# A change to a kernel

A Trainium2 kernel in raw Bass. Each change is traced through the code before it is run; then its result is given, and at the end why.

## The inputs

From the reference program:

~~~python
kernel_name = 'mk_adaln_attn_ffn_d1_seqx_r8_9f5fc6'
~~~

The reference program's inputs, by name, type and shape:

~~~text
x: float32 [8, 128, 128]
itok_B_0_2: int32 [8]
itok_B_0_8: int32 [8]
L0_cond_expert_wi: float32 [4, 128, 512]
L0_cond_expert_wo: float32 [4, 512, 128]
L0_cond_share_wi: float32 [3, 128, 512]
L0_cond_share_wo: float32 [3, 512, 128]
L0_cond_gate_vecs: float32 [3, 4]
L0_cond_gate_w1: float32 [512, 128]
L0_cond_gate_w2: float32 [128, 4]
L0_attn_Wq: float32 [128, 1024]
L0_attn_Wk: float32 [128, 1024]
L0_attn_Wv: float32 [128, 1024]
L0_attn_Wo: float32 [1024, 128]
L0_attn_bo: float32 [128]
L0_cond2_W1: float32 [10, 128, 32]
L0_cond2_b1: float32 [10, 32]
L0_cond2_W2: float32 [10, 32, 128]
L0_cond2_b2: float32 [10, 128]
L0_cond2_gamma: float32 [10, 128]
L0_cond2_beta: float32 [10, 128]
L0_ffn_ln1_w: float32 [128]
L0_ffn_c_attn_w: float32 [128, 384]
L0_ffn_c_proj_w: float32 [128, 128]
L0_ffn_ln2_w: float32 [128]
L0_ffn_router_w: float32 [128, 8]
L0_ffn_w1: float32 [128, 2048]
L0_ffn_w2: float32 [2048, 128]
~~~

## The kernel

This version passes the check below. Parts that the changes do not touch are left out, as marked.

~~~python
from contextlib import ExitStack
import concourse.bass as bass
from concourse import mybir
F32 = mybir.dt.float32
BF16 = mybir.dt.bfloat16
I32 = mybir.dt.int32
ALU = mybir.AluOpType
ACT = mybir.ActivationFunctionType
AX = mybir.AxisListType
P = 128
B = 8
D = 128
H = 16
HG = 4
NG = H // HG
NEG = -1.0e30
EPS = 1e-5
def build_program(nc, x, itype, ilang, exp_wi, exp_wo, sh_wi, sh_wo, gate_vecs, gate_w1, gate_w2,
                  wq, wk, wv, wo, bo, ad_w1, ad_b1, ad_w2, ad_b2, ad_gamma, ad_beta,
                  ln1_w, c_attn, c_proj, ln2_w, router_w, moe_w1, moe_w2, out):
    NT, E = gate_vecs.shape[0], exp_wi.shape[0]
    NS, FS = sh_wi.shape[0], sh_wi.shape[2]
    FC = FS // P
    A = ad_w1.shape[2]
    NE = router_w.shape[1]
    MC = moe_w1.shape[1] // NE // P
    DH1 = wq.shape[1] // H
    DH2 = D // H
    NCH = wq.shape[1] // P
    GB = 4
    GM = 2
    NP = 3
    with ExitStack() as ctx:
        def sb(name, shape, dt=F32):
            return ctx.enter_context(nc.sbuf_tensor(name, shape, dt))
        def sem(name):
            return ctx.enter_context(nc.semaphore(name))
        bank = [ctx.enter_context(nc.psum_tensor(f"bank{i}", [P, 512], F32)) for i in range(8)]
# ... lines 39 to 46 left out
        wq_s = sb("wq_s", [P, H * DH1])
        wk_s = sb("wk_s", [P, H * DH1])
        wv_s = sb("wv_s", [P, H * DH1])
        wo_s = sb("wo_s", [P, NCH, D])
# ... lines 51 to 66 left out
        ident = sb("ident", [P, P])
# ... lines 68 to 73 left out
        xbo = x_all
# ... lines 75 to 79 left out
        x2 = sb("x2", [P, B, D])
# ... lines 81 to 101 left out
        oT1 = sb("oT1", [P, NCH, P])
# ... lines 103 to 105 left out
        x3, xn, xg, yn, y_s, u2, zn, z_s = (eT[:, i] for i in range(B))
# ... lines 107 to 111 left out
        yT = sb("yT", [P, P])
# ... lines 113 to 117 left out
        q2_dram = [nc.dram_tensor(f"q2_dram{b}", [P, NP, P], BF16).ap() for b in range(B)]
        k2_dram = [nc.dram_tensor(f"k2_dram{b}", [NP, P, NP, P], BF16).ap() for b in range(B)]
# ... lines 120 to 133 left out
        ld_gate, ld_qkv, ld_wo, ld_ffn, ld_moe = sem("ld_gate"), sem("ld_qkv"), sem("ld_wo"), sem("ld_ffn"), sem("ld_moe")
# ... lines 135 to 141 left out
        shared_out, expert_out = sem("shared_out"), sem("expert_out")
        gate_mm, gate_relu, gate_q, gate_shift, gate_exp = (sem("gate_mm"), sem("gate_relu"), sem("gate_q"),
                                                            sem("gate_shift"), sem("gate_exp"))
        combined = sem("combined")
        proj_done, qv_evac, k_evac = sem("proj_done"), sem("qv_evac"), sem("k_evac")
        scores, negmax_done, exp_done, rinv_done, norm_done, pT_psum, pT_done, pv_done = (
            [sem(f"{name}{t}") for t in (1, 2)]
            for name in ("scores", "negmax_done", "exp_done", "rinv_done", "norm_done", "pT_psum", "pT_done", "pv_done"))
        oT_done, wo_done, x2_done = sem("oT_done"), sem("wo_done"), sem("x2_done")
        f1_mm, x2T_done, hA_done, x2b_done = sem("f1_mm"), sem("x2T_done"), sem("hA_done"), sem("x2b_done")
        var_done, rstd_done, y_done, yT_done = sem("var_done"), sem("rstd_done"), sem("y_done"), sem("yT_done")
# ... lines 153 to 155 left out
        oT2_done, out2_psum, u2_done, varz_done, rstdz_done = (sem("oT2_done"), sem("out2_psum"), sem("u2_done"),
                                                               sem("varz_done"), sem("rstdz_done"))
# ... lines 158 to 172 left out
        b_proj, b_adapt, b_score, b_probT, b_out1, b_out2 = bank[0], bank[1], bank[2:4], bank[4:6], bank[6], bank[7]
# ... lines 174 to 185 left out
        def at_step(s):
            return [e if 0 <= e < B else None for e in (s + 1, s, s - 1, s - 2, s - 4, s - 5, s - 6)]
        def hidden_bank(n):
            return bank[n % 4] if n < group_uses else (b_score[1], b_probT[1])[n % 2]
        def shared_bank(si):
            return bank[4 + si % 2] if si < NS else b_out2
        def picked_bank(b):
            return bank[6] if b < GB else b_adapt
# ... lines 194 to 200 left out
        def score2_bank(m):
            return b_score[1 if m < both_from else m % 2]
        def moe_bank(k):
            return b_proj if k < NE else (b_proj, b_adapt)[k % 2]
# ... lines 205 to 207 left out
        def hidden_moe(n):
            return (b_probT[0], b_score[0] if n < 4 else b_out1)[n % 2]
        def relu_sem(n):
            return relu_act if n % 2 == 0 else relu_dve
        def v2_heads(tile):
            per_group = tile[:, :].rearrange("p (g w) -> p g w", g=NG)[:, :, 0:P]
            return per_group.rearrange("p g (j c) -> p g j c", j=HG)[:, :, :, 0:DH2]
        block = ctx.enter_context(nc.Block())
        @block.sync
        def _(sp):
# ... lines 218 to 224 left out
            def load_experts(b):
                t = sp.value_load(idx[0:1, b:b + 1], min_val=0, max_val=E - 2)
                if b >= 3:
                    sp.wait_ge(down_done, picked_job[b - 3] + 1)
                sp.dma_start(ewi[b % 3][:, :, :], exp_wi[bass.ds(t, 2)].rearrange("e d f -> d e f")).then_inc(ld_exp[b % 3], 16)
                sp.dma_start(ewo[b % 3][:, :, :, :],
                             exp_wo[bass.ds(t, 2)].rearrange("e (c p) d -> p e c d", p=P)).then_inc(ld_exp[b % 3], 16)
            def load_adapter(b):
                n = sp.value_load(idx[0:1, B + b:B + b + 1], min_val=0, max_val=ad_w1.shape[0] - 1)
                s = b % 2
                if b >= 2:
                    sp.wait_ge(u_done, b - 1)
                row = lambda w: w[bass.ds(n, 1), :]
                sp.dma_start(aw1[s][:, :], ad_w1[bass.ds(n, 1)].rearrange("n h a -> (n h) a")).then_inc(ld_ad[s], 16)
                sp.dma_start(aw2[s][:, :], ad_w2[bass.ds(n, 1)].rearrange("n a h -> (n a) h")).then_inc(ld_ad[s], 16)
                sp.dma_start(ab1[s][:, :], row(ad_b1).rearrange("n a -> a n")).then_inc(ld_ad[s], 16)
                sp.dma_start(ab2[s][:, :], row(ad_b2).broadcast_to([P, D])).then_inc(ld_ad[s], 16)
                sp.dma_start(agam[s][:, :], row(ad_gamma).broadcast_to([P, D])).then_inc(ld_ad[s], 16)
                sp.dma_start(abet[s][:, :], row(ad_beta).broadcast_to([P, D])).then_inc(ld_ad[s], 16)
# ... lines 244 to 251 left out
            sp.dma_start(gw2[:, :], gate_w2).then_inc(ld_gate, 16)
            sp.dma_start(wq_s[:, :], wq).then_inc(ld_qkv, 16)
            sp.dma_start(wk_s[:, :], wk).then_inc(ld_qkv, 16)
            sp.dma_start(wv_s[:, :], wv).then_inc(ld_qkv, 16)
            load_experts(3)
            sp.dma_start(wo_s[:, :, :], wo.rearrange("(c p) d -> p c d", p=P)).then_inc(ld_wo, 16)
            for b in range(4, B):
                load_experts(b)
# ... lines 260 to 295 left out
        def _(pool):
            g = nc.gpsimd
            steps = [0]
            def link(ins):
                steps[0] += 1
                ins.then_inc(pool_chain, 1)
                pool.wait_ge(pool_chain, steps[0])
# ... lines 303 to 305 left out
            pool.wait_ge(id_done, 1)
            g.tensor_copy(ident_bf[:, :], ident[:, :]).then_inc(const_done, 1)
            g.memset(ones[:, :], 1.0).then_inc(const_done, 1)
            g.memset(minus_half[:, :], -0.5).then_inc(const_done, 1)
# ... lines 310 to 319 left out
            pool.wait_ge(ld_xb, 16)
            pool.wait_ge(ld_wo, 32)
            pool.wait_ge(xT_psum, B)
            g.tensor_tensor(xbo[:, :, :], x_all[:, :, :], bo_bc[:, :].unsqueeze(1).broadcast_to([P, B, D]),
                            ALU.add).then_inc(xbo_done, 1)
            def normalise(t, b, gr_):
                heads = slice(gr_ * HG, (gr_ + 1) * HG)
                part = prob[t][b % 2][:, heads, :]
                pool.wait_ge(rinv_done[t], NG * b + gr_ + 1)
                g.tensor_tensor(part, part, rinv[t][b % 2][:, heads].unsqueeze(2).broadcast_to([P, HG, P]),
                                ALU.mult).then_inc(norm_done[t], 1)
            def power(k, ready, count, done):
                pool.wait_ge(ready, count)
                g.tensor_tensor(rstd[:, k:k + 1], veps[:, k:k + 1], minus_half[:, :], ALU.pow).then_inc(done, 1)
            def split(a):
                q_and_k = pieces[a % 2][:, 0:2 * NP, :].rearrange("p (c i) t -> p c i t", c=2)
                pool.wait_ge(qk_done, a + 1)
                if a >= 2:
                    pool.wait_ge(pack_out, 64 * (a - 1))
                link(g.tensor_copy(q_and_k[:, :, 0, :], qk2[a % 2][:, :, :]))
                link(g.tensor_tensor(residue[:, :, :], qk2[a % 2][:, :, :], q_and_k[:, :, 0, :], ALU.subtract))
                link(g.tensor_copy(q_and_k[:, :, 1, :], residue[:, :, :]))
                g.tensor_tensor(q_and_k[:, :, 2, :], residue[:, :, :], q_and_k[:, :, 1, :], ALU.subtract).then_inc(split_done, 1)
                g.tensor_copy(pieces[a % 2][:, 2 * NP:3 * NP - 1, :],
                              pieces[a % 2][:, NP:2 * NP - 1, :]).then_inc(split_done, 1)
            for step in range(n_steps):
# ... lines 346 to 349 left out
                if a is not None:
                    pool.wait_ge(x2_done, a + 1)
                    pool.wait_ge(ld_ad[a % 2], 96 * (a // 2 + 1))
                    if a >= 1:
                        pool.wait_ge(var_done, 2 * a - 1)
                    g.tensor_tensor(x2b[:, :], x2[:, a, :], ab2[a % 2][:, :], ALU.add).then_inc(x2b_done, 1)
                for gr_ in range(NG):
                    if n1 is not None:
# ... lines 358 to 364 left out
                if c2 is not None:
                    power(2, varz_done, c2 + 1, rstdz_done)
                    g.tensor_tensor(acc[:, c2, :], u2[:, :], x2[:, c2, :], ALU.add).then_inc(acc_init, 1)
        @block.tensor
        def _(pe):
            mm = nc.tensor.matmul
            pe.wait_ge(id_done, 1)
            for b in range(B):
                pe.wait_ge(ld_x if b < GB else ld_xb, 16)
                nc.tensor.transpose(bank[6 + b // GB][:, (b % GB) * P:(b % GB + 1) * P], x_all[:, b, :],
                                    ident[:, :]).then_inc(xT_psum, 1)
            def up(k):
                job = jobs[k]
# ... lines 378 to 385 left out
                for j in range(uses[k]):
# ... lines 387 to 391 left out
                    elif n >= 4:
                        pe.wait_ge(relu_sem(n), (n - (4 if n < group_uses else 2)) // 2 + 1)
                    if job[0] == "shared":
                        last = mm(hidden_bank(n)[:, :], swi[:, i, j * P:(j + 1) * P],
# ... lines 396 to 401 left out
            def down(k):
                job = jobs[k]
                if job[0] == "shared":
                    _, grp, i = job
                    si = grp * NS + i
                    if si >= 2:
                        pe.wait_ge(shared_out, si - 1 if si < NS else si)
                    for c in range(FC):
                        n = first_use[k] + c
# ... lines 411 to 413 left out
                else:
                    b = job[1]
                    if b:
                        pe.wait_ge(expert_out, b)
                    else:
                        pe.wait_ge(xT_done, 2)
# ... lines 420 to 427 left out
            def gate_in(grp):
                entries = slice(grp * GB, (grp + 1) * GB)
                pe.wait_ge(ld_gate, 32)
                pe.wait_ge(shared_out, NS * (grp + 1))
                pe.wait_ge(expert_out, GB * (grp + 1))
                pe.wait_ge(xT_done, 2)
                parts = [eT[:, entries, 0]] + [sT[:, i, entries, 0] for i in range(NS)]
                for j, part in enumerate(parts):
                    last = mm(gate_bank[grp][:, 0:GB], gw1[:, j, :], part, start=(j == 0), stop=(j == NS))
                last.then_inc(gate_mm, 1)
            def gate_out(grp):
                pe.wait_ge(gate_q, grp + 1)
                pe.wait_ge(const_done, 4 + NE)
                mm(gate_bank[grp][:, GB:GB + GB * 4], ones[:, :], gq[:, :, :], start=True, stop=True).then_inc(gate_mm, 1)
            for k in range(group_jobs):
                up(k)
                if k:
                    down(k - 1)
            down(group_jobs - 1)
            gate_in(0)
            up(group_jobs)
            gate_out(0)
            up(group_jobs + 1)
            down(group_jobs)
            def project(b, j):
                pe.wait_ge(ld_qkv, 48)
                pe.wait_ge(combined, b + 1)
                if j == 0 and b:
                    pe.wait_ge(qv_evac, 4 * b)
                elif j in (1, 2):
                    pe.wait_ge(qv_evac, 4 * b + j)
                elif j in (3, 4):
                    pe.wait_ge(k_evac, 2 * b + j - 2)
                elif j == 5:
                    pe.wait_ge(qv_evac, 4 * b + 3)
                half = j % 2
                if j < 4:
                    w = wq_s if j < 2 else wk_s
                    for c in range(4):
                        ch = 4 * half + c
                        last = mm(b_proj[:, c * P:(c + 1) * P], w[:, ch * P:(ch + 1) * P], cT[:, b, :],
                                  start=True, stop=True)
                else:
                    last = mm(b_proj[:, :], cT[:, b, :], wv_s[:, half * 512:(half + 1) * 512], start=True, stop=True)
                last.then_inc(proj_done, 1)
            def free_scores(t, m):
                if m:
                    pe.wait_ge(exp_done[t], m)
            def score1(b, g):
                free_scores(0, b * NG + g)
                pe.wait_ge(qv_evac, 4 * b + 1 + g // 2)
                pe.wait_ge(k_evac, 2 * b + 1 + g // 2)
                for c in range(2):
                    ch = 2 * g + c
                    last = mm(b_score[0][:, c * 256:(c + 1) * 256], q1[b % 2][:, ch, :],
                              k1[b % 2][:, ch, :, :], start=True, stop=True)
                last.then_inc(scores[0], 1)
            def transpose_probs(t, b, g):
                m = b * NG + g
                pe.wait_ge(norm_done[t], m + 1)
                if m:
                    pe.wait_ge(pT_done[t], m)
                if t == 0 and m == (B - 1) * NG:
                    pe.wait_ge(gelu_done, 3)
                for h in range(HG):
                    last = nc.tensor.transpose(b_probT[t][:, h * P:(h + 1) * P],
                                               prob[t][b % 2][:, g * HG + h, :], ident[:, :])
                last.then_inc(pT_psum[t], 1)
            def values1(b, g):
                m = b * NG + g
                if g == 0 and b:
                    pe.wait_ge(x2_done, b)
                if g == 2:
                    pe.wait_ge(oT_done, 2 * b + 1)
                pe.wait_ge(qv_evac, 4 * b + 4)
                pe.wait_ge(pT_done[0], m + 1)
                for h in range(HG):
                    head = g * HG + h
                    ch, odd = divmod(head, 2)
                    last = mm(b_out1[odd * DH1:(odd + 1) * DH1, (ch % 4) * P:(ch % 4 + 1) * P],
                              v1[b % 2][:, head * DH1:(head + 1) * DH1], probT[0][m % 2][:, h, :],
                              start=True, stop=True)
                last.then_inc(pv_done[0], 1)
            def output1(b):
                pe.wait_ge(ld_wo, 32)
                pe.wait_ge(oT_done, 2 * b + 2)
                for c in range(NCH):
                    last = mm(b_out1[:, 0:D], oT1[:, c, :], wo_s[:, c, :], start=(c == 0), stop=(c == NCH - 1))
                last.then_inc(wo_done, 1)
            def adapter_transpose(a):
                pe.wait_ge(x2_done, a + 1)
                if a:
                    pe.wait_ge(qk_done, a)
                    pe.wait_ge(v_done, a)
                nc.tensor.transpose(b_adapt[:, 0:P], x2[:, a, :], ident[:, :]).then_inc(f1_mm, 1)
            def adapter_in(a):
                pe.wait_ge(ld_ad[a % 2], 96 * (a // 2 + 1))
                pe.wait_ge(x2T_done, a + 1)
                mm(b_adapt[0:A, 128:256], aw1[a % 2][:, :], x2T[:, :], start=True, stop=True).then_inc(f1_mm, 1)
            def adapter_out(a):
                pe.wait_ge(hA_done, a + 1)
                mm(b_adapt[:, 256:384], hA[:, :], aw2[a % 2][:, :], start=True, stop=True).then_inc(f1_mm, 1)
            def y_transpose(a):
                pe.wait_ge(y_done, a + 1)
                nc.tensor.transpose(b_adapt[:, 384:512], y_s[:, :], ident[:, :]).then_inc(f1_mm, 1)
            def project2(a):
                pe.wait_ge(ca_done, 1)
                pe.wait_ge(yT_done, a + 1)
                mm(b_adapt[:, 0:P], ca_s[:, 0:D], yT[:, :], start=True, stop=True)
                mm(b_adapt[:, P:2 * P], ca_s[:, D:2 * D], yT[:, :], start=True, stop=True)
                mm(b_adapt[:, 2 * P:3 * P], yT[:, :], ca_s[:, 2 * D:3 * D], start=True, stop=True).then_inc(f1_mm, 1)
            def score2(b, g):
                m = b * NG + g
                if m < both_from:
                    free_scores(1, m)
                elif m == both_from:
                    pe.wait_ge(gelu_done, 4)
                else:
                    pe.wait_ge(exp_done[1], m - 1)
                into = score2_bank(m)
                pe.wait_ge(ld_pack[b % 2], 96 * (b // 2 + 1))
                mm(into[:, :], ident_bf[:, :], causal[:, :, :], start=True, stop=False)
                for j in range(HG):
                    head = NG * j + g
                    last = mm(into[:, j * P:(j + 1) * P], q2p[b % 2][:, head, :], k2p[b % 2][:, head, :],
                              start=False, stop=(j == HG - 1))
                last.then_inc(scores[1], 1)
            def values2(b, g):
                m = b * NG + g
                if g == 0 and b:
                    pe.wait_ge(u2_done, b)
                pe.wait_ge(v_done, b + 1)
                pe.wait_ge(pT_done[1], m + 1)
                for j in range(HG):
                    cols = slice(32 * j, 32 * (j + 1))
                    last = mm(b_out2[cols, 0:P], v2[b % 4][:, g * P + 32 * j:g * P + 32 * (j + 1)],
                              probT[1][m % 2][:, j, :], start=(g == 0), stop=(g == NG - 1))
                last.then_inc(pv_done[1], 1)
            def output2(b):
                pe.wait_ge(oT2_done, b + 1)
                if b:
                    pe.wait_ge(zT_done, b)
                if b and b % GM == 0:
                    pe.wait_ge(lg_done, b // GM)
                mm(b_out2[:, 128:256], oT2[:, :], cp_s[:, :], start=True, stop=True).then_inc(out2_psum, 1)
            def z_transpose(b):
                pe.wait_ge(z_done, b + 1)
                if b + 1 < B:
                    pe.wait_ge(oT2_done, b + 2)
                nc.tensor.transpose(b_out2[:, 256:384], z_s[:, :], ident[:, :]).then_inc(zT_psum, 1)
            def router(grp):
                pe.wait_ge(zT_done, GM * (grp + 1))
                for bb in range(GM):
                    last = mm(b_out2[:, 384 + bb * NE:384 + (bb + 1) * NE], zT[:, grp * GM + bb, :], rw_s[:, :],
                              start=True, stop=True)
                last.then_inc(lg_psum, 1)
            def moe_in(n):
                g, e = divmod(n, NE)
                if n == 0:
                    pe.wait_ge(ld_moe, 32)
                    pe.wait_ge(pT_done[0], (B - 1) * NG)
                elif n == 1:
                    pe.wait_ge(exp_done[0], B * NG)
                elif n == 4:
                    pe.wait_ge(pT_done[0], B * NG)
                elif n == 5:
                    pe.wait_ge(x2_done, B)
                if e == 0:
                    pe.wait_ge(zT_done, GM * (g + 1))
                if n >= 2:
                    pe.wait_ge(gelu_done, n - 1)
                for c in range(MC):
                    last = mm(hidden_moe(n)[:, c * GM * P:(c + 1) * GM * P], mw1[:, (e * MC + c) * P:(e * MC + c + 1) * P],
                              zT[:, g * GM:(g + 1) * GM, :], start=True, stop=True)
                last.then_inc(moe_up, 1)
            def moe_out(k):
                e = k % NE
                if k == 0:
                    pe.wait_ge(qv_evac, 4 * B)
                elif k <= NE:
                    pe.wait_ge(moe_acc, k)
                elif k == NE + 1:
                    pe.wait_ge(qk_done, B)
                    pe.wait_ge(v_done, B)
                else:
                    pe.wait_ge(moe_acc, k - 1)
                pe.wait_ge(gelu_done, k + 1)
                for bb in range(GM):
                    for c in range(MC):
                        last = mm(moe_bank(k)[:, bb * P:(bb + 1) * P],
                                  hM[k % 4][:, (c * GM + bb) * P:(c * GM + bb + 1) * P], mw2[:, e * MC + c, :],
                                  start=(c == 0), stop=(c == MC - 1))
# ... lines 620 to 626 left out
            def moe(step, place):
                for n in chunks_at.get((step, place), ()):
                    moe_in(n)
                for k in units_at.get((step, place), ()):
                    moe_out(k)
            for step in range(n_steps):
# ... lines 633 to 635 left out
                for g in range(NG):
# ... lines 637 to 641 left out
                    if a is not None and g == 0:
                        adapter_transpose(a)
                    if pn is not None:
                        project(pn, g)
                    if c1 is not None and g:
                        values1(c1, g - 1)
                    if slot in up_in_slot:
                        up(up_in_slot[slot])
                    if slot in down_in_slot:
                        down(down_in_slot[slot])
                    if step == 2 and g == 0:
                        gate_out(1)
                    if c2 is not None:
                        transpose_probs(1, c2, g)
                    if n2 is not None:
                        score2(n2, g)
                    if a is not None and g == 0:
                        adapter_in(a)
                    if a is not None and g == 1:
                        adapter_out(a)
                    if c2 is not None and g:
                        values2(c2, g - 1)
                    moe(step, g)
                if c1 is not None:
                    values1(c1, NG - 1)
                if c2 is not None:
                    values2(c2, NG - 1)
                if pn is not None:
                    project(pn, 4)
                if a is not None:
                    y_transpose(a)
                if c1 is not None:
                    output1(c1)
                moe(step, "a")
                if r is not None:
                    z_transpose(r)
                if a is not None:
                    project2(a)
                if pn is not None:
                    project(pn, 5)
                moe(step, "b")
                if r is not None and r % GM == GM - 1:
                    router(r // GM)
                moe(step, "c")
                if c2 is not None:
                    output2(c2)
                moe(step, "d")
            moe_in(last_group)
            for k in range(last_group, n_units):
                if k + 1 < n_units:
                    moe_in(k + 1)
                moe_out(k)
        @block.scalar
        def _(act):
            a_ = nc.scalar.activation
            act.dma_start(idx_bc[:, :], itype.rearrange("(o b) -> o b", o=1).broadcast_to([P, B])).then_inc(ld_bc, 16)
            act.dma_start(gv[:, :, :], gate_vecs.rearrange("(o t) e -> o t e", o=1).broadcast_to([P, NT, E])).then_inc(ld_bc, 16)
            act.dma_start(bo_bc[:, :], bo.rearrange("(o d) -> o d", o=1).broadcast_to([P, D])).then_inc(ld_wo, 16)
            act.wait_ge(gv_done, 1)
            a_(gv[:, :, :], gv[:, :, :], ACT.Exp, scale=10.0).then_inc(gv_exp, 1)
            def relu(n):
                act.wait_ge(up_done, n + 1)
                if n >= 8:
                    act.wait_ge(down_done, job_of[n - 8] + 1)
                a_(hid[n % 8][:, :], hidden_bank(n)[:, :], ACT.Relu).then_inc(relu_act, 1)
            def shared_evac(k):
                _, grp, i = jobs[k]
                act.wait_ge(down_done, k + 1)
                a_(sT[:, i, grp * GB:(grp + 1) * GB, :], shared_bank(grp * NS + i)[:, :],
                   ACT.Copy).then_inc(shared_out, 1)
            def gate_relu_of(grp):
                act.wait_ge(gate_mm, 2 * grp + 1)
                if grp:
                    act.wait_ge(gate_q, grp)
                a_(gr[:, :], gate_bank[grp][:, 0:GB], ACT.Relu).then_inc(gate_relu, 1)
            def gate_exp_of(grp):
                part = slice(grp * GB, (grp + 1) * GB)
                act.wait_ge(gate_shift, grp + 1)
                a_(gl[:, part, :], gl[:, part, :], ACT.Exp).then_inc(gate_exp, 1)
            def relus(k):
                for n in range(first_use[k], first_use[k] + uses[k]):
                    if n % 2 == 0:
                        relu(n)
            def job_out(k):
                if jobs[k][0] == "shared":
                    shared_evac(k)
# ... lines 728 to 737 left out
            def exponentials(t, b, g):
                m = b * NG + g
                act.wait_ge(negmax_done[t], m + 1)
                if m >= 2 * NG:
                    act.wait_ge(pT_psum[t], m - 2 * NG + 1)
                for h in range(HG):
                    head = g * HG + h
                    shown = (score2_bank(m) if t else b_score[0])[:, h * P:(h + 1) * P]
                    last = a_(prob[t][b % 2][:, head, :], shown, ACT.Exp,
                              bias=negmax[t][b % 2][:, head:head + 1], accum_out=rowsum[t][b % 2][:, head:head + 1])
                last.then_inc(exp_done[t], 1)
            def evac_probs(t, b, g):
                m = b * NG + g
                act.wait_ge(pT_psum[t], m + 1)
                if m >= 2:
                    act.wait_ge(pv_done[t], m - 1)
                a_(probT[t][m % 2][:, :, :], b_probT[t][:, :], ACT.Copy).then_inc(pT_done[t], 1)
            def evac_q(b, half):
                act.wait_ge(proj_done, 6 * b + 1 + half)
                if b >= 2:
                    act.wait_ge(scores[0], NG * (b - 1))
                a_(q1[b % 2][:, 4 * half:4 * half + 4, :], b_proj[:, :], ACT.Copy,
                   scale=float(DH1) ** -0.5).then_inc(qv_evac, 1)
            def evac_v(b, half):
                act.wait_ge(proj_done, 6 * b + 5 + half)
                if b >= 2:
                    act.wait_ge(pv_done[0], NG * (b - 1))
                a_(v1[b % 2][:, half * 512:(half + 1) * 512], b_proj[:, :], ACT.Copy).then_inc(qv_evac, 1)
            def gelu(n):
                act.wait_ge(moe_up, n + 1)
                if n >= 4:
                    act.wait_ge(moe_down, n - 3)
                a_(hM[n % 4][:, :], hidden_moe(n)[:, :], ACT.Gelu).then_inc(gelu_done, 1)
            def router_exp(grp):
                part = slice(grp * GM, (grp + 1) * GM)
                act.wait_ge(r_shift, grp + 1)
                a_(r_c[:, part, :], r_a[:, part, :], ACT.Exp).then_inc(r_exp, 1)
            for j in range(6):
                if j < 2:
                    evac_q(0, j)
                elif j >= 4:
                    evac_v(0, j - 4)
                if j in up_in_projection:
                    relus(up_in_projection[j])
                if j in down_in_projection:
                    job_out(down_in_projection[j])
            for step in range(n_steps):
                pn, n1, c1, a, n2, c2, r = at_step(step)
                if step == 2:
                    gate_relu_of(1)
                if step in weights_at:
                    router_exp(weights_at[step])
                for g in range(NG):
                    slot = NG * step + g
                    if c1 is not None:
                        evac_probs(0, c1, g)
                    if n1 is not None:
                        exponentials(0, n1, g)
                    if pn is not None and g < 2:
                        evac_q(pn, g)
                    if c2 is not None:
                        evac_probs(1, c2, g)
                    if slot in up_in_slot:
                        relus(up_in_slot[slot])
                    if slot in down_in_slot:
                        job_out(down_in_slot[slot])
                    if step == 2 and g == 0:
                        gate_exp_of(1)
                    if n2 is not None:
                        exponentials(1, n2, g)
                    if a is not None and g == 0:
                        act.wait_ge(f1_mm, 5 * a + 2)
                        a_(hA[:, :], b_adapt[0:A, 128:256], ACT.Relu, bias=ab1[a % 2][:, :]).then_inc(hA_done, 1)
                    for n in chunks_at.get((step, g), ()):
                        gelu(n)
                if pn is not None:
                    evac_v(pn, 0)
                    evac_v(pn, 1)
                for place in "abcd":
                    for n in chunks_at.get((step, place), ()):
# ... lines 818 to 822 left out
        def _(dve):
            v = nc.vector
            steps = [0]
            def link(ins):
                steps[0] += 1
                ins.then_inc(dve_chain, 1)
                dve.wait_ge(dve_chain, steps[0])
            def bc(ap, n):
                return ap.unsqueeze(len(ap.shape)).broadcast_to(list(ap.shape) + [n])
# ... lines 832 to 835 left out
            for half in range(2):
                dve.wait_ge(xT_psum, GB * (half + 1))
                v.tensor_copy(xT[:, half * GB:(half + 1) * GB, :], bank[6 + half][:, :]).then_inc(xT_done, 1)
            dve.wait_ge(gv_exp, 1)
            link(v.tensor_reduce(gvm[:, :], gv[:, :, :], AX.X, ALU.add))
# ... lines 841 to 853 left out
            def relu(n):
                dve.wait_ge(up_done, n + 1)
                if n >= 8:
                    dve.wait_ge(down_done, job_of[n - 8] + 1)
                v.tensor_scalar(hid[n % 8][:, :], hidden_bank(n)[:, :], 0.0, None, ALU.max).then_inc(relu_dve, 1)
            def gate_products(grp):
                dve.wait_ge(gate_relu, grp + 1)
                if grp:
                    dve.wait_ge(gate_mm, 2 * grp)
                v.tensor_tensor(gq[:, :, :], bc(gr[:, :], 4), gw2[:, :].unsqueeze(1).broadcast_to([P, GB, 4]),
                                ALU.mult).then_inc(gate_q, 1)
            def gate_max(grp):
                part = slice(grp * GB, (grp + 1) * GB)
                dve.wait_ge(gate_mm, 2 * grp + 2)
                logits = gate_bank[grp][:, GB:GB + GB * 4].rearrange("p (b j) -> p b j", j=4)
                link(v.tensor_reduce(gm[:, part], logits, AX.X, ALU.max))
                v.tensor_tensor(gl[:, part, :], logits, bc(gm[:, part], 4), ALU.subtract).then_inc(gate_shift, 1)
            def gate_norm(grp):
                part = slice(grp * GB, (grp + 1) * GB)
                dve.wait_ge(gate_exp, grp + 1)
                link(v.tensor_reduce(gm[:, part], gl[:, part, :], AX.X, ALU.add))
                link(v.reciprocal(gm[:, part], gm[:, part]))
                link(v.tensor_tensor(gl[:, part, :], gl[:, part, :], bc(gm[:, part], 4), ALU.mult))
            def combine(b):
                grp = b // GB
                dve.wait_ge(expert_out, GB * (grp + 1))
                dve.wait_ge(shared_out, NS * (grp + 1))
                link(v.tensor_scalar(cT[:, b, :], eT[:, b, :], gl[:, b, 0:1], None, ALU.mult))
                for i in range(NS):
                    ins = v.scalar_tensor_tensor(cT[:, b, :], sT[:, i, b, :], gl[:, b, i + 1:i + 2], cT[:, b, :],
                                                 op0=ALU.mult, op1=ALU.add)
                    if i < NS - 1:
                        link(ins)
                ins.then_inc(combined, 1)
            def relus(k):
                for n in range(first_use[k], first_use[k] + uses[k]):
                    if n % 2:
                        relu(n)
            def job_out(k):
                if jobs[k][0] == "picked":
                    b = jobs[k][1]
                    dve.wait_ge(down_done, k + 1)
                    v.tensor_copy(eT[:, b, :], picked_bank(b)[:, 0:P]).then_inc(expert_out, 1)
            for k in range(group_jobs):
                relus(k)
# ... lines 899 to 909 left out
            def rowmax(t, b, g):
                m = NG * b + g
                dve.wait_ge(scores[t], m + 1)
                shown = score2_bank(m) if t else b_score[0]
                v.tensor_reduce(negmax[t][b % 2][:, g * HG:(g + 1) * HG],
                                shown[:, :].rearrange("p (h k) -> p h k", h=HG), AX.X, ALU.max,
                                negate=True).then_inc(negmax_done[t], 1)
            def inverse(t, b, g):
                dve.wait_ge(exp_done[t], NG * b + g + 1)
                v.reciprocal(rinv[t][b % 2][:, g * HG:(g + 1) * HG],
                             rowsum[t][b % 2][:, g * HG:(g + 1) * HG]).then_inc(rinv_done[t], 1)
            def evac_k(b, half):
                dve.wait_ge(pad_done, 2)
                dve.wait_ge(proj_done, 6 * b + 3 + half)
                if b >= 2:
                    dve.wait_ge(scores[0], NG * (b - 1))
                for odd in range(2):
                    rows = slice(odd * DH1, (odd + 1) * DH1)
                    last = v.tensor_copy(k1[b % 2][rows, 4 * half:4 * half + 4, odd, :],
                                         b_proj[rows, :].rearrange("p (c k) -> p c k", c=4))
                last.then_inc(k_evac, 1)
            def evac_o(b, half):
                dve.wait_ge(pv_done[0], NG * b + 2 * half + 2)
                if b:
                    dve.wait_ge(wo_done, b)
                v.tensor_copy(oT1[:, 4 * half:4 * half + 4, :], b_out1[:, :]).then_inc(oT_done, 1)
            def variance(k, src, done):
                link(v.bn_stats(stat[:, k, :], src))
                link(v.bn_aggr(mv[:, k, :], stat[:, k, :]))
                v.tensor_scalar(veps[:, k:k + 1], mv[:, k, 1:2], EPS, None, ALU.add).then_inc(done, 1)
            def standardise(k, dst, src):
                link(v.tensor_scalar(dst, src, mv[:, k, 0:1], rstd[:, k:k + 1], ALU.subtract, ALU.mult))
            def router_shift(grp):
                part = slice(grp * GM, (grp + 1) * GM)
                dve.wait_ge(lg_psum, grp + 1)
                v.tensor_copy(lg[:, part, :], b_out2[:, 384:384 + GM * NE]).then_inc(lg_done, 1)
                dve.wait_ge(lg_done, grp + 1)
                link(v.tensor_reduce(r_m[:, part], lg[:, part, :], AX.X, ALU.max))
                v.tensor_tensor(r_a[:, part, :], lg[:, part, :], bc(r_m[:, part], NE), ALU.subtract).then_inc(r_shift, 1)
# ... lines 949 to 952 left out
                def pick(dst):
                    link(v.tensor_tensor(b_, lg_, bc(m_, NE), ALU.is_equal))
                    link(v.tensor_tensor(b_, b_, rk, ALU.mult))
                    link(v.tensor_reduce(m_, b_, AX.X, ALU.max))
                    link(v.tensor_tensor(dst, rk, bc(m_, NE), ALU.is_equal))
# ... lines 958 to 962 left out
            def router_weights(grp):
                part = slice(grp * GM, (grp + 1) * GM)
                w_, m_ = wtok[:, part, :], r_m[:, part]
                dve.wait_ge(r_exp, grp + 1)
                link(v.tensor_tensor(w_, r_c[:, part, :], oh1[:, part, :], ALU.mult))
                link(v.tensor_reduce(m_, w_, AX.X, ALU.add))
                link(v.reciprocal(m_, m_))
                link(v.tensor_tensor(w_, w_, bc(m_, NE), ALU.mult))
            def moe_add(k):
                g, e = divmod(k, NE)
                if e == 0:
                    dve.wait_ge(acc_init, GM * (g + 1))
                dve.wait_ge(moe_down, k + 1)
                if e:
                    dve.wait_ge(moe_acc, k)
                for bb in range(GM):
                    b = g * GM + bb
                    last = v.scalar_tensor_tensor(acc[:, b, :], moe_bank(k)[:, bb * P:(bb + 1) * P],
                                                  wtok[:, b, e:e + 1], acc[:, b, :], op0=ALU.mult, op1=ALU.add)
                last.then_inc(moe_acc, 1)
            def moe_adds(step, place):
                for k in units_at.get((step, place), ()):
                    moe_add(k)
            for j in range(6):
                if j in (2, 3):
                    evac_k(0, j - 2)
                if j in up_in_projection:
                    relus(up_in_projection[j])
                if j in down_in_projection:
                    job_out(down_in_projection[j])
            for b in range(2, GB):
                combine(b)
            for step in range(n_steps):
                pn, n1, c1, a, n2, c2, r = at_step(step)
                if step == 2:
                    gate_products(1)
                for g in range(NG):
                    slot = NG * step + g
                    if n1 is not None:
                        rowmax(0, n1, g)
                        if g:
                            inverse(0, n1, g - 1)
                    if a is not None and g == 0:
                        dve.wait_ge(f1_mm, 5 * a + 1)
                        v.tensor_copy(x2T[:, :], b_adapt[:, 0:P]).then_inc(x2T_done, 1)
                    if pn is not None and g >= 2:
                        evac_k(pn, g - 2)
                    if a is not None and g == 2:
                        dve.wait_ge(rstd_done, 2 * a + 1)
                        standardise(0, xn[:, :], x3[:, :])
                        link(v.tensor_tensor(xg[:, :], xn[:, :], agam[a % 2][:, :], ALU.mult))
                        v.tensor_tensor(u_all[:, a, :], xg[:, :], abet[a % 2][:, :], ALU.add).then_inc(u_done, 1)
                        dve.wait_ge(u_done, a + 1)
                        variance(1, u_all[:, a, :], var_done)
                    if slot in up_in_slot:
                        relus(up_in_slot[slot])
                    if slot in down_in_slot:
                        job_out(down_in_slot[slot])
                    if step == 2 and g == 0:
                        gate_max(1)
                        gate_norm(1)
# ... lines 1024 to 1027 left out
                    if slot in combine_in_slot:
                        combine(combine_in_slot[slot])
                    if c1 is not None and g == 2:
                        evac_o(c1, 0)
                    if a is not None and g == 1:
                        dve.wait_ge(f1_mm, 5 * a + 3)
                        dve.wait_ge(x2b_done, a + 1)
                        link(v.tensor_tensor(x3[:, :], b_adapt[:, 256:384], x2b[:, :], ALU.add))
                        variance(0, x3[:, :], var_done)
                    if a is not None and g == 3:
                        dve.wait_ge(rstd_done, 2 * a + 2)
                        standardise(1, yn[:, :], u_all[:, a, :])
                        dve.wait_ge(ld_ffn, 80)
                        v.tensor_tensor(y_s[:, :], yn[:, :], ln1_bc[:, :], ALU.mult).then_inc(y_done, 1)
                    if r is not None and g == 1:
                        dve.wait_ge(rstdz_done, r + 1)
                        standardise(2, zn[:, :], u2[:, :])
                        v.tensor_tensor(z_s[:, :], zn[:, :], ln2_bc[:, :], ALU.mult).then_inc(z_done, 1)
                    if g == 0 and step in weights_at:
                        router_weights(weights_at[step])
                    moe_adds(step, g)
                if n1 is not None:
                    inverse(0, n1, NG - 1)
                if c1 is not None:
                    evac_o(c1, 1)
                if n2 is not None:
                    inverse(1, n2, NG - 1)
                if c2 is not None:
                    dve.wait_ge(pv_done[1], NG * (c2 + 1))
                    v.tensor_copy(oT2[:, :], b_out2[:, 0:P]).then_inc(oT2_done, 1)
                if a is not None:
                    dve.wait_ge(f1_mm, 5 * a + 4)
                    v.tensor_copy(yT[:, :], b_adapt[:, 384:512]).then_inc(yT_done, 1)
                if c1 is not None:
                    dve.wait_ge(wo_done, c1 + 1)
                    dve.wait_ge(xbo_done, 1)
                    v.tensor_tensor(x2[:, c1, :], b_out1[:, 0:D], xbo[:, c1, :], ALU.add).then_inc(x2_done, 1)
                moe_adds(step, "a")
                if r is not None:
                    dve.wait_ge(zT_psum, r + 1)
                    v.tensor_copy(zT[:, r, :], b_out2[:, 256:384]).then_inc(zT_done, 1)
                if a is not None:
                    dve.wait_ge(f1_mm, 5 * a + 5)
                    if a >= 2:
                        dve.wait_ge(split_done, 2 * (a - 1))
                    v.tensor_copy(qk2[a % 2][:, :, :], b_adapt[:, 0:2 * P]).then_inc(qk_done, 1)
                    if a >= 4:
                        dve.wait_ge(pv_done[1], NG * (a - 3))
                    dve.wait_ge(pad_done, 6)
                    v.tensor_copy(v2_heads(v2[a % 4]),
                                  b_adapt[:, 2 * P:3 * P].rearrange("p (j g d) -> p g j d", j=HG, g=NG)).then_inc(v_done, 1)
                moe_adds(step, "b")
                if r is not None and r % GM == GM - 1:
                    router_shift(r // GM)
                moe_adds(step, "c")
                if c2 is not None:
                    dve.wait_ge(out2_psum, c2 + 1)
                    if c2:
                        dve.wait_ge(acc_init, c2)
                    v.tensor_tensor(u2[:, :], b_out2[:, 128:256], u_all[:, c2, :], ALU.add).then_inc(u2_done, 1)
                    dve.wait_ge(u2_done, c2 + 1)
                    variance(2, u2[:, :], varz_done)
# ... lines 1090 to 1095 left out
_INS = ["x", "itok_B_0_2", "itok_B_0_8", "L0_cond_expert_wi", "L0_cond_expert_wo", "L0_cond_share_wi",
# ... lines 1097 to 1100 left out
_OUT_SHAPE = (8, 128, 128)
def kernel(**inputs):
# ... lines 1103 to 1107 left out
    for name in _INS:
        a = np.ascontiguousarray(inputs[name])
        arrays[f"in_{name}"] = a
        args.append(nc.dram_tensor(f"in_{name}", a.shape, mybir.dt.from_np(a.dtype), kind="ExternalInput").ap())
    args.append(nc.dram_tensor("out_0", _OUT_SHAPE, F32, kind="ExternalOutput").ap())
# ... lines 1113 to 1116 left out
~~~

## The check

Each version is built for the chip and then run in the instruction-level simulator with its race detector on. The run must end, and the outputs must be finite and agree with the reference within bounds. A version can fail by a data race, a semaphore race, a deadlock, NaN or inf, wrong values, a read of memory that it has not written, or a refusal by the build. The simulator fills memory that was never written with NaN and refuses most reads of bytes that still belong to an earlier tile. The race detector takes semaphore waits and drains, with what follows from them, as order. Queue order serves between TensorE's matmuls and transposes, except in the row-tile case below; on another engine it does not order a compute instruction's write after an earlier compute instruction's read, whatever the distance. It also counts as data races, when nothing orders them, two engines on one PSUM bank and 32-partition quadrant, reads included; two matmuls from different row tiles of one tiling mode into one bank and quadrant; and two Pool instructions in which different Q7 cores both read or both write the same 16 partitions, the cores being counted from each operand's start partition. A wait on an engine's compute instruction covers its earlier compute instructions. Most reads of SBUF or PSUM bytes last written under another tensor's name are refused, padding included.

## Change 1, to the kernel above

~~~diff
--- before.py
+++ after.py
@@ -455,14 +455,12 @@
                 if j == 0 and b:
                     pe.wait_ge(qv_evac, 4 * b)
                 elif j in (1, 2):
-                    pe.wait_ge(qv_evac, 4 * b + j)
-                elif j in (3, 4):
-                    pe.wait_ge(k_evac, 2 * b + j - 2)
-                elif j == 5:
-                    pe.wait_ge(qv_evac, 4 * b + 3)
+                    pe.wait_ge(k_evac, 2 * b + j)
+                elif j:
+                    pe.wait_ge(qv_evac, 4 * b + j - 2)
                 half = j % 2
                 if j < 4:
-                    w = wq_s if j < 2 else wk_s
+                    w = wk_s if j < 2 else wq_s
                     for c in range(4):
                         ch = 4 * half + c
                         last = mm(b_proj[:, c * P:(c + 1) * P], w[:, ch * P:(ch + 1) * P], cT[:, b, :],
@@ -496,7 +494,7 @@
             def values1(b, g):
                 m = b * NG + g
                 if g == 0 and b:
-                    pe.wait_ge(x2_done, b)
+                    pe.wait_ge(oT_done, 2 * b)
                 if g == 2:
                     pe.wait_ge(oT_done, 2 * b + 1)
                 pe.wait_ge(qv_evac, 4 * b + 4)
@@ -508,12 +506,17 @@
                               v1[b % 2][:, head * DH1:(head + 1) * DH1], probT[0][m % 2][:, h, :],
                               start=True, stop=True)
                 last.then_inc(pv_done[0], 1)
-            def output1(b):
-                pe.wait_ge(ld_wo, 32)
-                pe.wait_ge(oT_done, 2 * b + 2)
-                for c in range(NCH):
-                    last = mm(b_out1[:, 0:D], oT1[:, c, :], wo_s[:, c, :], start=(c == 0), stop=(c == NCH - 1))
-                last.then_inc(wo_done, 1)
+            def output1(b, half):
+                pe.wait_ge(oT_done, 2 * b + 1 + half)
+                if half == 0:
+                    pe.wait_ge(ld_wo, 32)
+                    pe.wait_ge(expert_out, B)
+                    if b >= 2:
+                        pe.wait_ge(var_done, 2 * (b - 2) + 1)
+                for c in range(half * NCH // 2, (half + 1) * NCH // 2):
+                    last = mm(b_adapt[:, 0:D], oT1[:, c, :], wo_s[:, c, :], start=(c == 0), stop=(c == NCH - 1))
+                if half:
+                    last.then_inc(wo_done, 1)
             def adapter_transpose(a):
                 pe.wait_ge(x2_done, a + 1)
                 if a:
@@ -529,10 +532,12 @@
                 mm(b_adapt[:, 256:384], hA[:, :], aw2[a % 2][:, :], start=True, stop=True).then_inc(f1_mm, 1)
             def y_transpose(a):
                 pe.wait_ge(y_done, a + 1)
-                nc.tensor.transpose(b_adapt[:, 384:512], y_s[:, :], ident[:, :]).then_inc(f1_mm, 1)
+                pe.wait_ge(gate_shift, 2)
+                nc.tensor.transpose(b_out2[:, 384:512], y_s[:, :], ident[:, :]).then_inc(f1_mm, 1)
             def project2(a):
                 pe.wait_ge(ca_done, 1)
                 pe.wait_ge(yT_done, a + 1)
+                pe.wait_ge(x2_done, min(a + 2, B))
                 mm(b_adapt[:, 0:P], ca_s[:, 0:D], yT[:, :], start=True, stop=True)
                 mm(b_adapt[:, P:2 * P], ca_s[:, D:2 * D], yT[:, :], start=True, stop=True)
                 mm(b_adapt[:, 2 * P:3 * P], yT[:, :], ca_s[:, 2 * D:3 * D], start=True, stop=True).then_inc(f1_mm, 1)
@@ -574,6 +579,7 @@
                 pe.wait_ge(z_done, b + 1)
                 if b + 1 < B:
                     pe.wait_ge(oT2_done, b + 2)
+                pe.wait_ge(yT_done, min(b + 5, B))
                 nc.tensor.transpose(b_out2[:, 256:384], z_s[:, :], ident[:, :]).then_inc(zT_psum, 1)
             def router(grp):
                 pe.wait_ge(zT_done, GM * (grp + 1))
@@ -591,7 +597,7 @@
                 elif n == 4:
                     pe.wait_ge(pT_done[0], B * NG)
                 elif n == 5:
-                    pe.wait_ge(x2_done, B)
+                    pe.wait_ge(oT_done, 2 * B)
                 if e == 0:
                     pe.wait_ge(zT_done, GM * (g + 1))
                 if n >= 2:
@@ -662,23 +668,24 @@
                     if c2 is not None and g:
                         values2(c2, g - 1)
                     moe(step, g)
+                if pn is not None:
+                    project(pn, 4)
                 if c1 is not None:
                     values1(c1, NG - 1)
+                    output1(c1, 0)
                 if c2 is not None:
                     values2(c2, NG - 1)
-                if pn is not None:
-                    project(pn, 4)
                 if a is not None:
                     y_transpose(a)
+                if pn is not None:
+                    project(pn, 5)
                 if c1 is not None:
-                    output1(c1)
+                    output1(c1, 1)
                 moe(step, "a")
                 if r is not None:
                     z_transpose(r)
                 if a is not None:
                     project2(a)
-                if pn is not None:
-                    project(pn, 5)
                 moe(step, "b")
                 if r is not None and r % GM == GM - 1:
                     router(r // GM)
@@ -753,7 +760,7 @@
                     act.wait_ge(pv_done[t], m - 1)
                 a_(probT[t][m % 2][:, :, :], b_probT[t][:, :], ACT.Copy).then_inc(pT_done[t], 1)
             def evac_q(b, half):
-                act.wait_ge(proj_done, 6 * b + 1 + half)
+                act.wait_ge(proj_done, 6 * b + 3 + half)
                 if b >= 2:
                     act.wait_ge(scores[0], NG * (b - 1))
                 a_(q1[b % 2][:, 4 * half:4 * half + 4, :], b_proj[:, :], ACT.Copy,
@@ -761,7 +768,7 @@
             def evac_v(b, half):
                 act.wait_ge(proj_done, 6 * b + 5 + half)
                 if b >= 2:
-                    act.wait_ge(pv_done[0], NG * (b - 1))
+                    act.wait_ge(pv_done[0], NG * (b - 2) + 2 * half + 2)
                 a_(v1[b % 2][:, half * 512:(half + 1) * 512], b_proj[:, :], ACT.Copy).then_inc(qv_evac, 1)
             def gelu(n):
                 act.wait_ge(moe_up, n + 1)
@@ -773,8 +780,8 @@
                 act.wait_ge(r_shift, grp + 1)
                 a_(r_c[:, part, :], r_a[:, part, :], ACT.Exp).then_inc(r_exp, 1)
             for j in range(6):
-                if j < 2:
-                    evac_q(0, j)
+                if j in (2, 3):
+                    evac_q(0, j - 2)
                 elif j >= 4:
                     evac_v(0, j - 4)
                 if j in up_in_projection:
@@ -793,8 +800,8 @@
                         evac_probs(0, c1, g)
                     if n1 is not None:
                         exponentials(0, n1, g)
-                    if pn is not None and g < 2:
-                        evac_q(pn, g)
+                    if pn is not None and g >= 2:
+                        evac_q(pn, g - 2)
                     if c2 is not None:
                         evac_probs(1, c2, g)
                     if slot in up_in_slot:
@@ -920,7 +927,7 @@
                              rowsum[t][b % 2][:, g * HG:(g + 1) * HG]).then_inc(rinv_done[t], 1)
             def evac_k(b, half):
                 dve.wait_ge(pad_done, 2)
-                dve.wait_ge(proj_done, 6 * b + 3 + half)
+                dve.wait_ge(proj_done, 6 * b + 1 + half)
                 if b >= 2:
                     dve.wait_ge(scores[0], NG * (b - 1))
                 for odd in range(2):
@@ -984,8 +991,8 @@
                 for k in units_at.get((step, place), ()):
                     moe_add(k)
             for j in range(6):
-                if j in (2, 3):
-                    evac_k(0, j - 2)
+                if j < 2:
+                    evac_k(0, j)
                 if j in up_in_projection:
                     relus(up_in_projection[j])
                 if j in down_in_projection:
@@ -1005,8 +1012,8 @@
                     if a is not None and g == 0:
                         dve.wait_ge(f1_mm, 5 * a + 1)
                         v.tensor_copy(x2T[:, :], b_adapt[:, 0:P]).then_inc(x2T_done, 1)
-                    if pn is not None and g >= 2:
-                        evac_k(pn, g - 2)
+                    if pn is not None and g < 2:
+                        evac_k(pn, g)
                     if a is not None and g == 2:
                         dve.wait_ge(rstd_done, 2 * a + 1)
                         standardise(0, xn[:, :], x3[:, :])
@@ -1057,11 +1064,11 @@
                     v.tensor_copy(oT2[:, :], b_out2[:, 0:P]).then_inc(oT2_done, 1)
                 if a is not None:
                     dve.wait_ge(f1_mm, 5 * a + 4)
-                    v.tensor_copy(yT[:, :], b_adapt[:, 384:512]).then_inc(yT_done, 1)
+                    v.tensor_copy(yT[:, :], b_out2[:, 384:512]).then_inc(yT_done, 1)
                 if c1 is not None:
                     dve.wait_ge(wo_done, c1 + 1)
                     dve.wait_ge(xbo_done, 1)
-                    v.tensor_tensor(x2[:, c1, :], b_out1[:, 0:D], xbo[:, c1, :], ALU.add).then_inc(x2_done, 1)
+                    v.tensor_tensor(x2[:, c1, :], b_adapt[:, 0:D], xbo[:, c1, :], ALU.add).then_inc(x2_done, 1)
                 moe_adds(step, "a")
                 if r is not None:
                     dve.wait_ge(zT_psum, r + 1)
~~~

### Trace

1. The diff, in order.
   - `project`: K goes first, then Q, then V; waits on `k_evac` and `qv_evac` are renumbered.
   - `values1`: at g == 0 it waits on `oT_done` instead of `x2_done`.
   - `output1`: split into halves and moved from `b_out1` to `b_adapt[:, 0:D]`, with waits on `oT_done`, `ld_wo`, `expert_out` and `var_done`.
   - `y_transpose`: moved from `b_adapt[:, 384:512]` to `b_out2[:, 384:512]`, adding `gate_shift` 2.
   - `project2`: adds `x2_done`. `z_transpose`: adds `yT_done`. `moe_in` n == 5: waits on `oT_done`.
   - PE step tail: reordered.
   - ACT: `evac_q` and `evac_v` counts and places.
   - DVE: `evac_k` counts and places; `yT` reads `b_out2`; `x2` reads `b_adapt`.

2. Projection counts. Does each overwrite of `b_proj` wait for its reader? For b = 0, j = 1 and 2 wait for `k_evac` 1 and 2; j = 3, 4, 5 wait for `qv_evac` 1, 2, 3. For b = 3 they are 7 and 8, then 13, 14, 15, and j = 0 waits for 12. `evac_k` waits for `proj_done` 6b+1+half, `evac_q` for 6b+3+half and `evac_v` for 6b+5+half. For b = 7 these are 43/44, 45/46 and 47/48, which matches the new job order.

3. Can the moved evacuations stall? In slots g = 0 and 1, DVE evacuates K after `project(pn, g)`. In g = 2 and 3, ACT evacuates Q. `project(pn, 4)` needs 4b+2, signalled by `evac_q(pn, 1)` at g = 3. `evac_v(b, half)` waits for `pv_done[0]` at 4(b-2)+2·half+2. The first half of `v1` holds heads 0 to 7, read by `values1(b-2, 0)` and `(b-2, 1)`; with b = 2 the values are 2 and 4. The batch b-2 is c1 in that step, and `values1(c1, 3)` is ahead of `project(pn, 5)`. No cycle appears.

4. `b_out1` after the move. `values1(b, 0)` waits for `oT_done` 2b, so both halves of batch b-1 have been copied out. `values1(b, 2)` keeps 2b+1. `moe_in(5)` waits for 16, the last copy. `output1` no longer uses this bank, so the dropped `x2_done` waits are not needed there.

5. `output1` in `b_adapt`: is `var_done` 2(b-2)+1 one adapter too early? `at_step` gives c1 = s-1 and a = s-2, so in step 2 b = 1 and a = 0, and the b >= 2 condition gives no wait at all. However, the first half waits for `oT_done` 2b+1. That comes from `evac_o(c1, 0)` at g = 2, issued on DVE after `v.tensor_tensor(x3[:, :], b_adapt[:, 256:384], ...)` at g = 1, and a wait covers earlier DVE instructions. The ACT read for `hA` was waited for by `adapter_out` through `hA_done`. The order exists without `var_done`.

6. Does anything disturb the accumulation between the halves? With H·DH1 = 1024, NCH is 8; c = 0..3 and then 4..7 run, with `start` only at c = 0. Between them stand `values2` (`b_out2`), `y_transpose` (`b_out2`) and `project(pn, 5)` (`b_proj`). No matmul enters `b_adapt`, so its bits stay set. `project2(a)` waits for `x2_done` a+2, the batch c1 of that step. `adapter_transpose` in the next step waits for `x2_done` a+1, the same sum. `evac_o` waits for `wo_done` b before rewriting `oT1`.

7. `expert_out` 8 in step 1: could it come only later? DVE runs `gate_products(1)` at the head of step 2, and that depends through `gate_relu` on the group-1 gate matmul. `gate_in(1)` waits for `expert_out` 8, so the DVE `job_out` calls for all picked jobs must precede step 2. The call site of `gate_in(1)` is left out, but the DVE order settles it for the passing version.

8. `y_transpose` in `b_out2`, steps 2 to 4. c2 is None, so only gate and shared work of group 1 could use this bank. `gate_shift` 2 follows the gate chain, and that chain needs the shared evacuations. The assignment of `gate_bank` is not printed; nothing visible collides here.

9. The same call in step 5: a = 3, c2 = 0, r None. PE issues `values2(0, 3)`, which raises `pv_done[1]` to 4, then
   `pe.wait_ge(y_done, a + 1)` (4), `pe.wait_ge(gate_shift, 2)` and `nc.tensor.transpose(b_out2[:, 384:512], y_s[:, :], ident[:, :])`.
   DVE has `dve.wait_ge(pv_done[1], NG * (c2 + 1))` (4) and `v.tensor_copy(oT2[:, :], b_out2[:, 0:P])`. Both touch bank 7 in all four quadrants. Does anything order them?

10. Copy before transpose? DVE raises `y_done` to 4 at g = 3. After it come `inverse(0, 5, 3)`, `evac_o(4, 1)`, `inverse(1, 1, 3)` and only then the `oT2` copy. The wait for `y_done` therefore covers nothing as late as the copy. PE does not wait for `oT2_done` here. `output1(4, 0)` stands before `values2` and waits only for `oT_done` 9, an earlier event as well.

11. Transpose before copy? The copy waits for `pv_done[1]` 4, raised by the matmul ahead of the transpose. The preceding DVE waits are `exp_done`, `pv_done[0]` and `wo_done` 4 (raised in the previous step); none needs `f1_mm` 19 from this transpose. The DVE wait `f1_mm, 5 * a + 4` comes after the copy. Neither order is enforced.

12. Do disjoint columns help? No. The Trainium skill's page on PSUM says a TensorE write and a VectorE access to one bank and quadrant at once collide even at disjoint columns. `z_transpose` shows the guard needed for this copy: with b = r = c2-1 it waits for `oT2_done` b+2 = c2+1. `y_transpose` now stands ahead of that wait. The pair recurs in steps 5 to 9, for c2 = 0..4 with a = 3..7.

13. The remaining uses of `b_out2`. `z_transpose(r)` waits for `yT_done` r+5 = a+1, which orders the `yT` read before it. `router` comes later still, and `router_shift` precedes the next `y_done` on DVE. The u2 read is covered by `u2_done` at the next `values2(b, 0)`. The `values2` group has ended before the transpose, so its sum is intact.

14. Weighing: the projection reorder and the `b_adapt` accumulation close. The unordered pair in step 5, the TensorE transpose into bank 7 against the VectorE copy out of bank 7, stays open in both directions. No certain deadlock or earlier wrong value stands before it. The forecast is a data race reported as a PSUM bank conflict.

Verdict before the run: it fails with a data race (chance of passing: 4 in 100).

### Result

The version failed with a data race.

~~~text
PsumBankConflict: PSUM bank conflict (core 0): DVE READ(bank7) and the earlier PE WRITE(bank7) both use PSUM bank 7, partitions 0-31, and nothing orders them: the earlier instruction is PE instruction #660 and engine DVE is only synchronized with PE instructions through #659.
Prior Instruction I-2035 :  PE Matmult wait:S[gate_shift]>=2 out=[dt.float32@bank7_set+384:[[512, 128], [1, 128]]] in=[dt.float32@ident_set:[[128, 128], [1, 128]], dt.float32@eT_set+512:[[1024, 128], [1, 128]]] start_tensor_calc=True stop_tensor_calc=True is_transpose=True tile_size=(128, 128) tile_position=(0, 0)  update:S[f1_mm]++1
Current Instruction I-4680 : DVE TensorCopy wait:S[pv_done2]>=4 out=[dt.float32@oT2_set:[[128, 128], [1, 128]]] in=[dt.float32@bank7_set:[[512, 128], [1, 128]]]  update:S[oT2_done]++1
~~~

## Trying a fix

Steps 9 to 12 found this fault: I-2035 is the transpose for a = 3, I-4680 the `oT2` copy for c2 = 0, and `pv_done2` 4 reaches PE only through #659, one short of #660. A repair needs `oT2_done` c2+1 = a-2 before `y_transpose`.

~~~diff
--- before.py
+++ after.py
@@ -534,4 +534,6 @@
                 pe.wait_ge(y_done, a + 1)
                 pe.wait_ge(gate_shift, 2)
+                if a >= 3:
+                    pe.wait_ge(oT2_done, a - 2)
                 nc.tensor.transpose(b_out2[:, 384:512], y_s[:, :], ident[:, :]).then_inc(f1_mm, 1)
             def project2(a):
~~~

With c2 = a-3, the wait takes 1 to 5 in steps 5 to 9, so each copy ends before the transpose. After `y_done` the copy needs from the other engines `pv_done[1]`, `pv_done[0]`, `exp_done`, the previous step's `wo_done` and, in steps 8 and 9, `moe_down`, all from work ahead of `y_transpose`, so no cycle appears. `project2` waits for `yT_done` before `output2` writes the bank. The remaining risk is a later fault that the stop in step 5 hid, or one in left-out lines. Chance of passing: 90 in 100.

The patched version passed the check.

The run confirms that `oT2_done` a-2 closes the pair without a deadlock; the patched version was not run on a chip. The patch cures the fault. It gives up the overlap of the transpose, and of the TensorE work queued behind it, with the `oT2` copy. "A repair needs `oT2_done` c2+1" is too narrow: an order in either direction would separate the two.

## Why change 1 failed

The deciding rule comes from the check and the Trainium skill's page on PSUM: two engines on one bank and quadrant need an order, disjoint columns included. Before the change the transpose wrote `b_adapt`, bank 1, while the copy read bank 7. A chip would be exposed too: the page gives status 1004 and mostly wrong data for colliding readers. Whether this pair overlaps in time there was not run.

The trace in hindsight. Steps 9 to 12 decided it, and their conclusion holds. A statement in step 10 is false: it says that `output1(4, 0)` "waits only for `oT_done` 9", but the printed function also waits for `ld_wo` 32, `expert_out` 8 and `var_done` 2·(4-2)+1 = 5. All are raised without the copy. Steps 7 and 8 rest partly on left-out lines: the call of `gate_in(1)` and the assignment of `gate_bank`. The pass of the patched version, which keeps those lines, supports both closings in the simulator. It likewise reports no fault in the projection reorder and the split sum in `b_adapt`.

To carry over. When a PSUM output moves to another bank, list every other engine's access to that bank that shares a 32-partition quadrant with the output, at any columns, in the same loop step and in the others, and find for each pair an order by waits, direct or through other instructions. A wait on the instruction just before the new write does not cover the write.
